# Moving the two layer-norm transposes out of the three-bank ring into the spare columns of the score banks

A Trainium2 kernel in raw Bass, reviewed for correctness before it was run.

## The reference

~~~python
import numpy as np
import jax
import jax.numpy as jnp
def _softmax(x, axis=-1):
    return jax.nn.softmax(x, axis=axis)
def _gelu(x):
    return jax.nn.gelu(x, approximate=True)
def _silu(x):
    return jax.nn.silu(x)
def _sigmoid(x):
    return jax.nn.sigmoid(x)
def _layernorm(x, axis=-1, eps=1e-05):
    m = jnp.mean(x, axis=axis, keepdims=True)
    v = jnp.var(x, axis=axis, keepdims=True)
    return (x - m) / jnp.sqrt(v + eps)
def _scatter_add(tgt, idx, src, axis=0):
    return tgt.at[idx].add(src)
def _segment_sum(src, seg, n):
    return jax.ops.segment_sum(src, seg, n)
kernel_name = 'mk_xattn_ffn_d1_seqx_r4_7d5f06'
def setup_inputs(seed: int=0):
    np.random.seed(seed)
    _w = jnp.asarray
    def _rec_inputs():
        import jax
        import jax.numpy as jnp
        _rk = jax.random.key(seed)
        x = -0.0002928 + 1 * jax.random.normal(jax.random.fold_in(_rk, 1), (32, 256, 256), jnp.float32)
        _lenS = 256 - jax.random.randint(jax.random.fold_in(_rk, 7), (32,), 0, max(1, 256 // 4) + 1, jnp.int32)
        _lenS2 = 256 - jax.random.randint(jax.random.fold_in(_rk, 8), (32,), 0, max(1, 256 // 4) + 1, jnp.int32)
        _ctx_1024P = jax.random.normal(jax.random.fold_in(_rk, 11), (32, 16, 256), jnp.float32)
        _ctx_1024c = jax.random.dirichlet(jax.random.fold_in(_rk, 511), 0.3 * jnp.ones((16,), jnp.float32), (32, 256))
        _ctx_1024t = jnp.einsum('bsk,bkd->bsd', _ctx_1024c, _ctx_1024P)
        _ctx_1024t = _ctx_1024t * jax.lax.rsqrt(jnp.mean(jnp.square(_ctx_1024t)) + 1e-12) * 0.953939
        ctx_1024 = -1.39393e-06 + 0.999914 * (_ctx_1024t + 0.3 * jax.random.normal(jax.random.fold_in(_rk, 611), (32, 256, 256), jnp.float32))
        _validS = jnp.arange(256)[None, :] < _lenS[:, None]
        _validS2 = jnp.arange(256)[None, :] < _lenS2[:, None]
        _causal = jnp.tril(jnp.ones((256, 256), dtype=bool))
        mask_BxS2_bf0 = jnp.logical_not(jnp.ones((32, 256), dtype=bool))
        return (x, ctx_1024, mask_BxS2_bf0)
    x, ctx_1024, mask_BxS2_bf0 = _rec_inputs()
    def _L0_xattn_setup():
        import jax, jax.numpy as jnp
        import numpy as np
        DIM = 256
        HEADS = 16
        DIM_HEAD = 64
        INNER = HEADS * DIM_HEAD
        B, N = (2, 512)
        SCALE = DIM_HEAD ** (-0.5)
        key = jax.random.key(seed)
        ks = jax.random.split(key, 9)
        s_in = 1.0 / np.sqrt(DIM)
        s_inner = 1.0 / np.sqrt(INNER)
        return {'q': jax.random.normal(ks[0], (B, N, DIM), jnp.float32), 'k': jax.random.normal(ks[1], (B, N, DIM), jnp.float32), 'v': jax.random.normal(ks[2], (B, N, DIM), jnp.float32), 'Wq': jax.random.normal(ks[3], (DIM, INNER), jnp.float32) * s_in, 'Wk': jax.random.normal(ks[4], (DIM, INNER), jnp.float32) * s_in, 'Wv': jax.random.normal(ks[5], (DIM, INNER), jnp.float32) * s_in, 'Wo': jax.random.normal(ks[6], (INNER, DIM), jnp.float32) * s_inner, 'bo': jax.random.normal(ks[7], (DIM,), jnp.float32) * s_inner, 'mask': jnp.zeros((B, N), dtype=bool)}
    _L0_xattn_all = _L0_xattn_setup()
    _L0_xattn_in = {k: v for k, v in _L0_xattn_all.items() if k in ('Wq', 'Wk', 'Wv', 'Wo', 'bo')}
    del _L0_xattn_all
    def _L0_ffn_setup():
        import jax, jax.numpy as jnp
        import numpy as np
        B, K, D = (128, 32, 256)
        E = 32
        H = int(D * 0.25)
        def _rsqrt_uniform(key, shape, d):
            bound = d ** (-0.5)
            return jax.random.uniform(key, shape, jnp.float32, -bound, bound)
        key = jax.random.key(seed)
        ks = jax.random.split(key, 7)
        return {'x': jax.random.normal(ks[0], (B, K, D), jnp.float32), 'router_w': _rsqrt_uniform(ks[1], (E, D), D), 'router_b': _rsqrt_uniform(ks[2], (E,), D), 'weights1': _rsqrt_uniform(ks[3], (E, D, H), H), 'bias1': _rsqrt_uniform(ks[4], (E, H), H), 'weights2': _rsqrt_uniform(ks[5], (E, H, D), D), 'bias2': _rsqrt_uniform(ks[6], (E, D), D)}
    _L0_ffn_all = _L0_ffn_setup()
    _L0_ffn_in = {k: v for k, v in _L0_ffn_all.items() if k in ('router_w', 'router_b', 'weights1', 'bias1', 'weights2', 'bias2')}
    del _L0_ffn_all
    return {'x': x, 'ctx_1024': ctx_1024, 'mask_BxS2_bf0': mask_BxS2_bf0, 'L0_xattn_Wq': _L0_xattn_in['Wq'], 'L0_xattn_Wk': _L0_xattn_in['Wk'], 'L0_xattn_Wv': _L0_xattn_in['Wv'], 'L0_xattn_Wo': _L0_xattn_in['Wo'], 'L0_xattn_bo': _L0_xattn_in['bo'], 'L0_ffn_router_w': _L0_ffn_in['router_w'], 'L0_ffn_router_b': _L0_ffn_in['router_b'], 'L0_ffn_weights1': _L0_ffn_in['weights1'], 'L0_ffn_bias1': _L0_ffn_in['bias1'], 'L0_ffn_weights2': _L0_ffn_in['weights2'], 'L0_ffn_bias2': _L0_ffn_in['bias2']}
def reference(x, ctx_1024, mask_BxS2_bf0, L0_xattn_Wq, L0_xattn_Wk, L0_xattn_Wv, L0_xattn_Wo, L0_xattn_bo, L0_ffn_router_w, L0_ffn_router_b, L0_ffn_weights1, L0_ffn_bias1, L0_ffn_weights2, L0_ffn_bias2):
    import jax
    import jax.numpy as jnp
    def _L0_xattn_ref(q, k, v, Wq, Wk, Wv, Wo, bo, mask):
        import jax, jax.numpy as jnp
        import numpy as np
        DIM = 256
        HEADS = 16
        DIM_HEAD = 64
        INNER = HEADS * DIM_HEAD
        B, N = (2, 512)
        SCALE = DIM_HEAD ** (-0.5)
        b, n, _ = q.shape
        h, d = (HEADS, DIM_HEAD)
        def split_heads(x):
            return x.reshape(b, n, h, d).transpose(0, 2, 1, 3)
        qh = split_heads(q @ Wq)
        kh = split_heads(k @ Wk)
        vh = split_heads(v @ Wv)
        dots = jnp.einsum('bhid,bhjd->bhij', qh, kh) * SCALE
        mask_value = -jnp.finfo(dots.dtype).max
        dots = jnp.where(mask[:, None, None, :], mask_value, dots)
        causal = jnp.triu(jnp.ones((n, n), dtype=bool), k=1)
        dots = jnp.where(causal[None, None, :, :], mask_value, dots)
        attn = jax.nn.softmax(dots, axis=-1)
        out = jnp.einsum('bhij,bhjd->bhid', attn, vh)
        out = out.transpose(0, 2, 1, 3).reshape(b, n, h * d)
        return out @ Wo + bo
    def _L0_ffn_ref(x, router_w, router_b, weights1, bias1, weights2, bias2):
        import jax, jax.numpy as jnp
        import numpy as np
        B, K, D = (128, 32, 256)
        E = 32
        H = int(D * 0.25)
        def _rsqrt_uniform(key, shape, d):
            bound = d ** (-0.5)
            return jax.random.uniform(key, shape, jnp.float32, -bound, bound)
        b, k, d = x.shape
        x_flat = x.reshape(-1, d)
        n = x_flat.shape[0]
        logits = x_flat @ router_w.T + router_b
        routed_idx = jnp.argmax(logits, axis=-1)
        def expert_mlp(w1, b1, w2, b2):
            h = jax.nn.relu(x_flat @ w1 + b1)
            return jax.nn.relu(h @ w2 + b2)
        y_all = jax.vmap(expert_mlp)(weights1, bias1, weights2, bias2)
        out_flat = y_all[routed_idx, jnp.arange(n)]
        return out_flat.reshape(b, k, d)
    x = x + _L0_xattn_ref(_layernorm(x, axis=-1), ctx_1024, ctx_1024, L0_xattn_Wq, L0_xattn_Wk, L0_xattn_Wv, L0_xattn_Wo, L0_xattn_bo, mask_BxS2_bf0)
    x = x + _L0_ffn_ref(_layernorm(x, axis=-1), L0_ffn_router_w, L0_ffn_router_b, L0_ffn_weights1, L0_ffn_bias1, L0_ffn_weights2, L0_ffn_bias2)
    return x
_drawn_inputs = setup_inputs
def setup_inputs(seed=0):
    import zlib
    import numpy as np
    out = dict(_drawn_inputs(seed))
    spreads = {}
    factors = {'L0_ffn_bias1': 6.571}
    for name, (base, spread) in spreads.items():
        noise = np.random.default_rng([zlib.crc32(name.encode()), seed]).standard_normal(out[name].shape)
        drawn = base * np.exp(spread * noise) if base else spread * noise
        out[name] = jnp.asarray(drawn.astype(out[name].dtype))
    for name, factor in factors.items():
        out[name] = (out[name] * factor).astype(out[name].dtype)
    return out
~~~

## The kernel before

This version passed the check below.

Parts that the change does not touch are left out, as marked.

~~~python
from contextlib import ExitStack
import concourse.bass as bass
from concourse import mybir
ALU = mybir.AluOpType
ACT = mybir.ActivationFunctionType
AX = mybir.AxisListType
F32 = mybir.dt.float32
F16 = mybir.dt.float16
F32R = mybir.dt.float32r
BF16 = mybir.dt.bfloat16
I32 = mybir.dt.int32
U32 = mybir.dt.uint32
U8 = mybir.dt.uint8
P = 128
EPS = 1e-5
MASKED = -2.0 ** 122
def wait_apart(eng, passed, sem, value):
    eng.wait_ge(sem, value)
    if not isinstance(value, int):
        eng.sem_inc(passed, 1)
def attention_moe(nc, x, ctx, mask, Wq, Wk, Wv, Wo, bo, router_w, router_b, w1, b1, w2, b2, out):
    B, N, D = x.shape
    INNER = Wq.shape[1]
    DH = 64
    H = INNER // DH
    E = router_w.shape[1]
    HID = w1.shape[2]
    SCALE = DH ** -0.5
    TT = N // P
    KD = D // P
    NT = B * TT
    PAIRS = H // 2
    U = 16
    W = 8
    NP = B * N // P // 2 + E // 2
    NET = 2 * NP
    NROW = NET * P
    ROW = D + 4
    NOBODY = float(1 << 20)
    assert TT == 2 and KD == 2 and H == 16 and HID == 64 and E == 32
    with ExitStack() as es:
        phase = ExitStack()
        def kept(name, shape, dt=F32):
            return es.enter_context(nc.sbuf_tensor(name, shape, dt))
        def sb(name, shape, dt=F32):
            return phase.enter_context(nc.sbuf_tensor(name, shape, dt))
        def ps(name, *banks):
            return es.enter_context(nc.psum_tensor(name, [P, *banks, 512], F32))
        def sem(name):
            return es.enter_context(nc.semaphore(name))
# ... lines 51 to 62 left out
        RAW = {n: W2R[:, 8 * i:8 * i + 8, :].rearrange("p e d -> p (e d)")
               for i, n in enumerate("qkvo")}
        lists = nc.dram_tensor("lists", [NROW, ROW], F32).ap()
# ... lines 66 to 78 left out
        QT = sb("QT", [P, PAIRS, N])
        KT = sb("KT", [P, PAIRS, N])
        V = sb("V", [P, TT, INNER])
        Sm = sb("Sm", [P, 4, 2, 384])
        PT = sb("PT", [P, 2, 3 * 512])
# ... lines 84 to 87 left out
        MK = sb("MK", [P, 384], BF16)
# ... lines 89 to 93 left out
        OH = sb("OH", [P, TT, E], BF16)
# ... lines 95 to 187 left out
        s_rs2 = sem("rstd2_chain")
        s_xn2 = sem("xn2_ready")
        s_x2t_pe = sem("x2t_in_psum")
        s_x2t = sem("x2t_ready")
        s_lg_pe = sem("logits_in_psum")
        s_lg = sem("logits_read")
# ... lines 194 to 200 left out
        s_own = sem("owners_known")
        s_lrow = sem("list_rows_known")
        s_pad = sem("pad_ready")
        s_cleared = sem("first_lists_cleared")
        s_cleared2 = sem("later_lists_cleared")
        s_scat = [sem(f"rows_listed{i}") for i in range(TT)]
        s_w1r = sem("w1_in")
        s_w2r = sem("w2_in")
        QUADS = PAIRS // 2
        PIECES = ((("v2", 0), ("xt", 1), ("wo", -1)),
                  (("v3", 0), ("q0", 1), ("q1", 1), ("q2", 1)),
                  (("x2", -1), ("k0", 1), ("lg", -1), ("v0", 1), ("k1", 1)),
                  (("v1", 1), ("k2", 1), ("q3", 1), ("k3", 1)))
        FIRST = ("xt", "q0", "k0", "q1", "k1", "v0", "v1")
        FIRST_BANK = {name: (n - 7) % 3 for n, name in enumerate(FIRST)}
        FIRST_0 = (("v2", 0), ("q2", 0), ("k2", 0), ("q3", 0), ("k3", 0), ("xt", 1))
        def pieces(s, prev, nxt):
            if s == 0 and not prev:
                return FIRST_0
            return [(name, off) for name, off in PIECES[s] if (off >= 0 or prev) and (off <= 0 or nxt)]
        def banks(count):
            return [(n - count) % 3 for n in range(max(count, 3))]
        def bank_of(s, name, prev, nxt):
            names = [n for n, off in pieces(s, prev, nxt)]
            return banks(len(names))[names.index(name)]
        def emptied(name, b):
            if name[0] == "q":
                return s_q, 4 * b + int(name[1]) + 1
            if name[0] == "k":
                return s_k, 4 * b + int(name[1]) + 1
            if name == "v2":
                return s_v2, b + 1
            if name[0] == "v":
                return s_v, 3 * b + min(int(name[1]), 2) + 1
            if name == "xt":
                return s_xt, b + 1
            if name == "x2":
                return s_x2t, b + 1
            if name == "wo":
                return s_x1, b + 1
            return s_lg, b + 1
        xv = x.rearrange("b (t p) d -> b p t d", p=P)
        cv = ctx.rearrange("b (k p) n -> b p k n", p=P)
        PARTS = {"qa": slice(0, N), "ka": slice(0, N), "qb": slice(N, INNER), "kb": slice(N, INNER),
                 "va": slice(0, 512), "vb": slice(512, INNER)}
        SOURCE = {"q": Wq, "k": Wk, "v": Wv}
        def raw(part):
            return RAW[part[0]].rearrange("p (k n) -> p k n", k=KD)[:, :, PARTS[part]]
        def hi(part):
            return Wh[part[0]][:, :, PARTS[part]]
        def lo(part):
            return Wl[part[0]][:, :, PARTS[part]]
        def flat(t):
            return t[:].rearrange("p a b -> p (a b)")
        def G(b, s):
            return QUADS * b + s + 1
        def later(b, s, nxt):
            if s < QUADS:
                return b, s
            return (b + 1, s - QUADS) if nxt else None
        block = phase.enter_context(nc.Block(no_gpsimd_drain=True))
        @block.sync
        def _(sp):
# ... lines 264 to 296 left out
            def clear(part, done):
                rows = lists[part * (NROW // 8):(part + 1) * (NROW // 8), :].rearrange("(t p) r -> p t r", p=P)
                sp.dma_start(rows, pad[:].unsqueeze(1).broadcast_to([P, NET // 8, ROW])).then_inc(done, 16)
            sp.wait_ge(s_mkok, 1)
            sp.wait_ge(s_fold, 3)
# ... lines 302 to 310 left out
            sp.dma_start(ctx_in[:], cv[2]).then_inc(s_ctx, 16)
            sp.dma_start(W1R[:], w1.rearrange("e (p c) h -> p e (c h)", c=KD)).then_inc(s_w1r, 16)
            sp.wait_ge(s_wo_lo, 2)
            sp.wait_ge(s_vlo, 2)
# ... lines 315 to 328 left out
        def _(pool):
# ... lines 330 to 342 left out
            def lo_ctx(b):
                wait_apart(pool, s_passed, s_ct_hi, b + 1)
                nc.gpsimd.tensor_tensor(flat(CTl), flat(ctx_in), flat(CTh), ALU.subtract).then_inc(s_ct, 1)
            nc.gpsimd.memset(ident[:], 1.0).then_inc(s_ident, 1)
            nc.gpsimd.memset(minus_half[:], -0.5).then_inc(s_ident, 1)
            pool.wait_ge(s_ident, 2)
# ... lines 349 to 382 left out
            for i, part in enumerate(("va", "vb")):
                pool.wait_ge(s_wsplit, list(PARTS).index(part) + 1)
                nc.gpsimd.tensor_tensor(lo(part), raw(part), hi(part), ALU.subtract).then_inc(s_vlo, 1)
            def add_bias(b):
                wait_apart(pool, s_passed, s_res, 16 * b + 16)
# ... lines 388 to 423 left out
            with pool.Fori(5, B - 2) as b:
                iteration(b, True, True, True)
            iteration(B - 2, True, True, False)
            iteration(B - 1, True, True, False, False)
            listed(B - 2)
            root2(B - 1)
            listed(B - 1)
        @block.tensor
        def _(pe):
            def transposes(dst, src):
                for k in range(KD):
                    for it in range(TT):
                        last = nc.tensor.transpose(dst[:, k * N + it * P:k * N + (it + 1) * P],
                                                   src[:, it, k * P:(k + 1) * P], ident[:])
                return last
            def split3(dst, Ah, Al, Xh, Xl, ks):
                n = 0
                for a, z in ((Ah, Xh), (Ah, Xl), (Al, Xh)):
                    for k in ks:
                        last = nc.tensor.matmul(dst, a(k), z(k), start=(n == 0), stop=(n == 3 * len(ks) - 1))
                        n += 1
                return last
            def qk_chunk(name, b, dst):
                w, c = name[0], int(name[1])
                src_h, src_l = (XTh, XTl) if w == "q" else (CTh, CTl)
                if c == 0:
                    pe.wait_ge(s_ct if w == "k" else s_xt, b + 1)
                for i in range(2):
                    cols = slice((2 * c + i) * P, (2 * c + i + 1) * P)
                    last = split3(dst[:, i * N:(i + 1) * N], lambda k: Wh[w][:, k, cols], lambda k: Wl[w][:, k, cols],
                                  lambda k: src_h[:, k, :], lambda k: src_l[:, k, :], range(KD))
                last.then_inc(s_q_pe if w == "q" else s_k_pe, 1)
            def v_chunk(name, b, dst):
                i = int(name[1])
                jt, half = i % 2, i // 2
                rows, cols = slice(jt * P, (jt + 1) * P), slice(half * 512, half * 512 + 512)
                split3(dst[:, :], lambda k: CTh[:, k, rows], lambda k: CTl[:, k, rows],
                       lambda k: Wh["v"][:, k, cols], lambda k: Wl["v"][:, k, cols], range(KD)).then_inc(s_v_pe, 1)
            def wo(b, dst, pairs=range(PAIRS)):
                if isinstance(b, int) and b == 0:
                    pe.wait_ge(s_wo_lo, 2)
                pe.wait_ge(s_o, G(b, pairs[-1] // 2))
                for it in range(TT):
                    rows = slice(it * P, (it + 1) * P)
                    for a, z in ((OTh, Woh), (OTh, Wol), (OTl, Woh)):
                        for t in pairs:
                            last = nc.tensor.matmul(dst[:, it * D:(it + 1) * D], a[:, t, rows], z[:, t, :],
                                                    start=(it == 0 and a is OTh and z is Woh and t == 0),
                                                    stop=(a is OTl and t == PAIRS - 1), skip_group_check=True)
                if pairs[-1] == PAIRS - 1:
                    last.then_inc(s_wo_pe, 1)
            def logits(b, dst):
                pe.wait_ge(s_x2t, b + 1)
                for it in range(TT):
                    for k in range(KD):
                        last = nc.tensor.matmul(dst[:, it * E:(it + 1) * E], X2T[:, k, it * P:(it + 1) * P],
                                                rwT[:, k, :], start=(k == 0), stop=(k == KD - 1))
                last.then_inc(s_lg_pe, 1)
            def ranks(b, now):
                dst = psS[:, 0, 3 * P:4 * P]
                pe.wait_ge(s_sm, now)
                pe.wait_ge(s_oh, b + 1)
                for o, terms in ((0, ((upto, 0),)), (E, ((upto, 1), (ones_h, 0))),
                                 (2 * E, ((ones_h, 0), (ones_h, 1)))):
                    for n, (m, t) in enumerate(terms):
                        last = nc.tensor.matmul(dst[:, o:o + E], m[:], OH[:, t, :], start=(n == 0),
                                                stop=(n == len(terms) - 1))
                last.then_inc(s_pf_pe, 1)
            def xt(b, dst):
                pe.wait_ge(s_xn, 2 * b + 2)
                last = transposes(dst, xn)
                last.then_inc(s_xt_pe, 1)
            def scores(b, s, i, between=None):
                p = 2 * s + i
                for n, (it, o) in enumerate((((0, 0), (1, P)), ((1, P), (0, 0)))[i]):
                    if n and between:
                        between()
                    for side in range(2):
                        rows = slice(DH * side, DH * side + DH)
                        last = nc.tensor.matmul(psS[:, 2 * i + side, o:o + (it + 1) * P], QT[rows, p, it * P:(it + 1) * P],
                                                KT[rows, p, 0:(it + 1) * P], start=True, stop=True)
                last.then_inc(s_sc, 1)
            def scores_may_start(b, s, first=False):
# ... lines 507 to 510 left out
            def last_in(b, s, prev, nxt):
                if s > 0:
                    before = [(name, b + off) for name, off in pieces(s - 1, prev, nxt)]
                elif prev:
                    before = [(name, b - 1 + off) for name, off in pieces(QUADS - 1, prev, True)]
                else:
                    before = [(name, b) for name in FIRST]
                return dict(zip(banks(len(before)), before))
            def first_ready(b, s, prev, nxt):
# ... lines 520 to 532 left out
            def probs_t(b, s, part):
                for n in (range(0, 4), range(4, 12))[part]:
                    i, side, src = n // 6, n // 3 % 2, (2 * P, 0, P)[n % 3]
                    for h in range(2):
                        o, rows = 768 * h + n * DH, slice(DH * h, DH * h + DH)
                        last = nc.tensor.transpose(ring[:, o:o + DH], Sm[rows, 2 * (s % 2) + i, side, src:src + P],
                                                   ident[rows, rows])
                last.then_inc(s_pt_pe if part else s_pt_half, 1)
            def values(b, s, first=False):
                if not first:
# ... lines 543 to 546 left out
                if s == 2:
                    pe.wait_ge(s_v, 3 * b + 3)
                    pe.wait_ge(s_v2, b + 1)
                blocks_of = PT[:, s % 2, :].rearrange("p (h n c) -> p n h c", h=2, c=DH)
                for i in range(2):
                    for t in range(TT):
                        for side in range(2):
                            h = 2 * (2 * s + i) + side
                            q = 6 * i + 3 * side
                            blocks = (slice(q + 1, q + 3), slice(q, q + 1))[t]
                            last = nc.tensor.matmul(psO[DH * side:DH * side + DH, i * N + t * P:(i + 1) * N],
                                                    V[:, t, DH * h:DH * h + DH], blocks_of[:, blocks, :, :],
                                                    start=(t == 0), stop=(t == 1))
                last.then_inc(s_o_pe, 1)
            def piece(name, b, dst):
                if name[0] in "qk":
                    qk_chunk(name, b, dst)
                elif name[0] == "v":
                    v_chunk(name, b, dst)
                elif name == "lg":
                    logits(b, dst)
                elif name == "x2":
                    pe.wait_ge(s_xn2, 2 * b + 2)
                    transposes(dst, xn2).then_inc(s_x2t_pe, 1)
                elif name == "wo":
                    wo(b, dst)
                else:
                    xt(b, dst)
            def busy(count):
                for _ in range(count):
                    nc.tensor.matmul(psS[:, 2, :], Wh["q"][:, 0, 0:P], Wh["q"][:, 0, 0:512], start=True, stop=True)
            def iteration(b, prev, nxt):
                for s in range(QUADS):
                    ahead = later(b, s + 1, nxt)
                    if ahead:
                        if s == 0 and prev and not (isinstance(b, int) and b == 1):
                            pe.wait_ge(s_pf, b - 1)
                        scores_may_start(*ahead)
                        scores(*ahead, 0, lambda: first_ready(b, s, prev, nxt))
                        probs_t(b, s, 0)
                        scores(*ahead, 1, lambda: second_ready(b, s, prev, nxt))
                        probs_t(b, s, 1)
                    else:
                        first_ready(b, s, prev, nxt)
                        probs_t(b, s, 0)
                        second_ready(b, s, prev, nxt)
                        probs_t(b, s, 1)
                    if s > 0:
                        values(b, s - 1, not prev and s == 1)
                    elif prev:
                        values(b - 1, QUADS - 1)
                    now = pieces(s, prev, nxt)
                    for n, (name, off) in enumerate(now):
                        if n < 3:
                            pe.wait_ge(s_pt, 3 * G(b, s) - 2 + n)
                        else:
                            pe.wait_ge(*emptied(now[n - 3][0], b + now[n - 3][1]))
                        piece(name, b + off, psR[:, banks(len(now))[n], :])
                        if s == QUADS - 1 and prev and n == 0:
                            ranks(b - 1, 8 * G(*ahead))
            pe.wait_ge(s_ident, 3)
            for _ in range(22):
                nc.tensor.matmul(psO[:, 0:P], ident[:], ident[:], start=True, stop=True)
            need = {"q0": (s_wlo, 1), "k0": (s_wlo, 2), "q1": (s_wlo, 3), "k1": (s_wlo, 4), "v0": (s_vlo, 1)}
            for n, name in enumerate(FIRST):
                dst = psR[:, FIRST_BANK[name], :]
                if n >= 3:
                    pe.wait_ge(*emptied(FIRST[n - 3], 0))
                if name in need:
                    pe.wait_ge(*need[name])
                piece(name, 0, dst)
                if name == "xt":
                    for _ in range(6):
                        nc.tensor.matmul(psO[:, 0:P], ident[:], ident[:], start=True, stop=True)
                if name == "k0":
                    scores_may_start(0, 0, True)
                    scores(0, 0, 0)
                    scores(0, 0, 1)
            pe.wait_ge(s_small, 80)
            pe.wait_ge(s_vlo, 2)
            iteration(0, False, True)
            iteration(1, True, True)
            with pe.Fori(2, B - 1) as b:
                iteration(b, True, True)
            iteration(B - 1, True, False)
            ranks(B - 2, 8 * G(B - 1, QUADS - 1))
            pe.wait_ge(s_pt, 3 * G(B - 1, QUADS - 1) - 2)
            wo(B - 1, psR[:, 0, :], range(0, 4))
            values(B - 1, QUADS - 1)
            wo(B - 1, psR[:, 0, :], range(4, 6))
            wo(B - 1, psR[:, 0, :], range(6, PAIRS))
            busy(12)
            pe.wait_ge(s_xn2, 2 * B)
            transposes(psR[:, 1, :], xn2).then_inc(s_x2t_pe, 1)
            busy(2)
            logits(B - 1, psR[:, 2, :])
            busy(6)
            ranks(B - 1, 8 * G(B - 1, QUADS - 1))
            busy(12)
        def act_read(name, b, bank):
            src = psR[:, bank, :]
            if name[0] in "qk":
                c = int(name[1])
                pe_done, done, T = (s_q_pe, s_q, QT) if name[0] == "q" else (s_k_pe, s_k, KT)
                nc.scalar.wait_ge(pe_done, 4 * b + c + 1)
                nc.scalar.activation(T[:, 2 * c:2 * c + 2, :].rearrange("p a n -> p (a n)"), src[:, :], ACT.Copy
                                     ).then_inc(done, 1)
            elif name == "v2":
                nc.scalar.wait_ge(s_v_pe, 4 * b + 3)
                nc.scalar.activation(V[:, 0, 512:1024], src[:, :], ACT.Copy).then_inc(s_v2, 1)
            elif name == "xt":
                nc.scalar.wait_ge(s_xt_pe, b + 1)
                nc.scalar.activation(flat(XTh), src[:, :], ACT.Copy).then_inc(s_xt_hi, 1)
            elif name == "x2":
                nc.scalar.wait_ge(s_x2t_pe, b + 1)
                nc.scalar.activation(X2T.rearrange("p a n -> p (a n)"), src[:, :], ACT.Copy).then_inc(s_x2t, 1)
        def dve_read(name, b, bank):
            src = psR[:, bank, :]
            if name[0] == "v":
                i = int(name[1])
                nc.vector.wait_ge(s_v_pe, 4 * b + i + 1)
                nc.vector.tensor_copy(V[:, i % 2, 512 * (i // 2):512 * (i // 2) + 512], src[:, :]).then_inc(s_v, 1)
            elif name == "xt":
                nc.vector.wait_ge(s_xt_hi, b + 1)
                nc.vector.tensor_tensor(flat(XTl), src[:, :], flat(XTh), ALU.subtract).then_inc(s_xt, 1)
            elif name == "lg":
                nc.vector.wait_ge(s_lg_pe, b + 1)
                for it in range(TT):
                    last = nc.vector.tensor_tensor(lg[:, it, :], src[:, it * E:(it + 1) * E], rb_b[:], ALU.add)
                last.then_inc(s_lg, 1)
        @block.scalar
        def _(act):
            def probs_out(b, s, count):
                act.wait_ge(s_pt_pe, G(b, s))
                if not isinstance(b, int) or G(b, s) > 2:
                    act.wait_ge(s_o_pe, G(b, s) - 2)
                for k in banks(count)[:3]:
                    nc.scalar.activation(PT[:, s % 2, 512 * k:512 * k + 512], psR[:, k, :], ACT.Copy).then_inc(s_pt, 1)
            def exps(b, s, i, side):
                for it, o in ((0, 0), (1, P)):
# ... lines 687 to 691 left out
            def hi_o(b, s):
                act.wait_ge(s_o_pe, G(b, s))
                if s == 0 and not (isinstance(b, int) and b == 0):
                    act.wait_ge(s_wo_pe, b)
                nc.scalar.activation(OTh[:, 2 * s:2 * s + 2, :].rearrange("p a n -> p (a n)"), psO[:, :], ACT.Copy
                                     ).then_inc(s_o_hi, 1)
            def hi_ctx(b):
                wait_apart(act, s_passed, s_fold, 3 * b + 3)
                if not isinstance(b, int) or b > 0:
                    act.wait_ge(s_v_pe, 4 * b)
                nc.scalar.activation(flat(CTh), flat(ctx_in), ACT.Copy).then_inc(s_ct_hi, 1)
            def iteration(b, prev, nxt):
                for s in range(QUADS):
                    ahead = later(b, s + 1, nxt)
                    here = pieces(s, prev, nxt)
                    def read(*names):
                        for name, off in here:
                            if name in names:
                                act_read(name, b + off, bank_of(s, name, prev, nxt))
                    def exp(i, side):
                        if ahead:
                            exps(*ahead, i, side)
                    if s == 2 or (s == 1 and prev):
                        exp(0, 0)
                    probs_out(b, s, len(here))
                    if s == 0:
                        if prev:
                            hi_o(b - 1, QUADS - 1)
                            exp(0, 0)
                            exp(0, 1)
                            read("xt")
                            exp(1, 0)
                            exp(1, 1)
                            read("v2")
                        else:
                            exp(0, 0)
                            read("v2", "q2")
                            exp(0, 1)
                            read("k2")
                            exp(1, 0)
                            read("q3")
                            exp(1, 1)
                            read("k3", "xt")
                            act.wait_ge(s_w[6], 16)
                            nc.scalar.activation(flat(Woh), RAW["o"], ACT.Copy).then_inc(s_wo_hi, 1)
                    if s == 1:
                        if not prev:
                            exp(0, 0)
                        exp(0, 1)
                        exp(1, 0)
                        exp(1, 1)
                        read("q0")
                        hi_o(b, 0)
                        if nxt:
                            hi_ctx(b + 1)
                        read("q1", "q2")
                    if s == 2:
                        read("x2")
                        exp(0, 1)
                        exp(1, 0)
                        read("k0")
                        exp(1, 1)
                        hi_o(b, 1)
                        read("k1")
                    if s == 3:
                        exp(0, 0)
                        exp(0, 1)
                        exp(1, 0)
                        exp(1, 1)
                        read("k2")
                        hi_o(b, 2)
                        read("q3", "k3")
            act.dma_start(maskrow[:], mask[0].partition_broadcast(P)).then_inc(s_mask, 16)
            def hi_part(part):
                i = list(PARTS).index(part)
                act.wait_ge(s_w[i], 16)
                nc.scalar.activation(hi(part), raw(part), ACT.Copy).then_inc(s_wsplit, 1)
            hi_part("qa")
            act_read("xt", 0, FIRST_BANK["xt"])
            hi_ctx(0)
            hi_part("ka")
            hi_part("qb")
            act_read("q0", 0, FIRST_BANK["q0"])
            hi_part("kb")
            act_read("k0", 0, FIRST_BANK["k0"])
            hi_part("va")
            hi_part("vb")
            for i in range(2):
                for side in range(2):
                    exps(0, 0, i, side)
                if i == 0:
                    act_read("q1", 0, FIRST_BANK["q1"])
            act_read("k1", 0, FIRST_BANK["k1"])
            iteration(0, False, True)
            with act.Fori(1, B - 1) as b:
                iteration(b, True, True)
            iteration(B - 1, True, False)
            hi_o(B - 1, QUADS - 1)
            act_read("x2", B - 1, 1)
        @block.vector
        def _(dve):
            def stats1(b):
                wait_apart(dve, s_passed, s_x, 16 * b + 16)
                for it in range(TT):
                    nc.vector.bn_stats(bst[:, it, :], x_in[:, it, :]).then_inc(s_ln, 1)
                wait_apart(dve, s_passed, s_ln, 4 * b + 2)
                for it in range(TT):
                    nc.vector.bn_aggr(mv[:, it, :], bst[:, it, :]).then_inc(s_ln, 1)
# ... lines 800 to 804 left out
            def apply1(b):
                dve.wait_ge(s_rs, 2 * b + 2)
                for it in range(TT):
                    nc.vector.tensor_scalar(xn[:, it, :], x_in[:, it, :],
                                            mv[:, it, 0:1], rstd[:, it:it + 1], ALU.subtract, ALU.mult
                                            ).then_inc(s_xn, 1)
            def residual(b, bank):
# ... lines 812 to 826 left out
            def apply2(b):
                dve.wait_ge(s_rs2, 2 * b + 2)
                for it in range(TT):
                    nc.vector.tensor_scalar(xn2[:, it, :], stg[:, it, 0:D], stg[:, it, D:D + 1],
                                            stg[:, it, D + 1:D + 2], ALU.subtract, ALU.mult).then_inc(s_xn2, 1)
            def largest(b):
                wait_apart(dve, s_passed, s_lg, b + 1)
# ... lines 834 to 849 left out
            CH = 9
# ... lines 851 to 868 left out
            def tiles_next(b):
                dve.wait_ge(s_rk, CH * b + 4)
                nc.vector.tensor_scalar(nxt_t[:], run_t[:], taken[:, 0:1], None, ALU.add)
                nc.vector.scalar_tensor_tensor(out=fresh[:], in0=run_t[:], scalar=taken[:, 0:1], in1=more_t[:],
                                               op0=ALU.add, op1=ALU.subtract).then_inc(s_rk, 1)
            def rows_next(b):
                dve.wait_ge(s_rk, CH * b + 5)
# ... lines 876 to 885 left out
            def rows_near(b):
                dve.wait_ge(s_rk, CH * b + 7)
                nc.vector.scalar_tensor_tensor(out=rank[:], in0=rank[:], scalar=float(P),
                                               in1=run_t[:].unsqueeze(1).broadcast_to([P, TT, E]),
                                               op0=ALU.is_lt, op1=ALU.mult)
                nc.vector.tensor_tensor(jump[:], last_t[:], cur[:], ALU.subtract).then_inc(s_rk, 1)
            def rows_all(b):
                dve.wait_ge(s_rk, CH * b + 8)
# ... lines 894 to 909 left out
            ROUTER_END = (rows_gap, rows_near, rows_all, rows_kept, row_places, row_numbers, fills)
            ROUTER = (largest, where_largest, expert_ids, one_hot, counted, tiles_over, tiles_more, tiles_run,
# ... lines 912 to 952 left out
            def lo_o(b, s):
                dve.wait_ge(s_o_hi, G(b, s))
                nc.vector.tensor_tensor(OTl[:, 2 * s:2 * s + 2, :].rearrange("p a n -> p (a n)"), psO[:, :],
                                        OTh[:, 2 * s:2 * s + 2, :].rearrange("p a n -> p (a n)"), ALU.subtract).then_inc(s_o, 1)
            def lo_wo(half):
                part = slice(1024 * half, 1024 * half + 1024)
# ... lines 959 to 961 left out
            def iteration(b, prev, prev2, nxt, more):
                for s in range(QUADS):
                    ahead = later(b, s + 1, nxt)
                    here = pieces(s, prev, nxt)
                    def read(*names):
                        for name, off in here:
                            if name in names:
# ... lines 969 to 978 left out
                    if s == 0:
# ... lines 980 to 987 left out
                        if nxt:
                            sum_ctx(b + 1)
                        route(prev2, b - 2, row_places)
                        if prev:
                            lo_o(b - 1, QUADS - 1)
                        route(prev2, b - 2, row_numbers)
                        if more and prev:
                            stats1(b + 2)
                        norm(0)
                        if prev:
                            read("xt")
                        norm(1)
                        route(prev2, b - 2, fills)
                        if not prev:
                            read("xt")
                            lo_wo(0)
                            stats1(b + 2)
                        elif more:
                            apply1(b + 2)
                        if nxt:
                            first_key(b + 1)
                    if s == 1:
                        if prev:
                            residual(b - 1, bank_of(0, "wo", prev, nxt))
                        mask(0, 0)
                        mask(0, 1)
# ... lines 1014 to 1017 left out
                        norm(0)
                        read("v3")
                        norm(1)
                        lo_o(b, 0)
                        if prev:
                            apply2(b - 1)
                        else:
                            lo_wo(1)
                            apply1(b + 2)
# ... lines 1027 to 1042 left out
                    if s == 3:
# ... lines 1044 to 1049 left out
                        norm(0)
                        read("v1")
                        route(prev, b - 1, counted)
                        route(prev, b - 1, tiles_over)
# ... lines 1054 to 1059 left out
            def lo_part(part):
                dve.wait_ge(s_wsplit, list(PARTS).index(part) + 1)
                nc.vector.tensor_tensor(lo(part), raw(part), hi(part), ALU.subtract).then_inc(s_wlo, 1)
            stats1(0)
            apply1(0)
            sum_ctx(0)
            dve.wait_ge(s_const, 16)
            first_key(0)
            mask_of(0)
            halve_of(0)
            lo_part("qa")
            dve_read("xt", 0, FIRST_BANK["xt"])
            lo_part("ka")
            lo_part("qb")
            lo_part("kb")
            masked(0, 0, 0, 0)
            masked(0, 0, 0, 1)
            masked(0, 0, 1, 0)
            masked(0, 0, 1, 1)
            stats1(1)
            apply1(1)
            normalised(0, 0, 0)
            dve_read("v0", 0, FIRST_BANK["v0"])
            normalised(0, 0, 1)
            dve_read("v1", 0, FIRST_BANK["v1"])
            iteration(0, False, False, True, True)
            iteration(1, True, False, True, True)
# ... lines 1087 to 1095 left out
            apply2(B - 1)
            dve_read("lg", B - 1, 2)
            for stage in ROUTER:
                stage(B - 1)
# ... lines 1100 to 1102 left out
        XS = [kept(f"XS{u}", [P, 2, ROW]) for u in range(U)]
        XH = [kept(f"XH{u}", [P, 2, D]) for u in range(W)]
        W1 = [kept(f"W1_{u}", [P, 2, KD * HID]) for u in range(W)]
        XHT = [kept(f"XHT{u}", [P, 2, KD, P]) for u in range(W)]
        HT = [kept(f"HT{u}", [HID + 1, 2, P]) for u in range(W)]
        Y = [kept(f"Y{u}", [P, 2, D]) for u in range(U)]
# ... lines 1109 to 1133 left out
        BEGUN = 3
        def slot(u):
            return slice(P * (u // 2 % 2), P * (u // 2 % 2) + P)
        with nc.Block(no_gpsimd_drain=True) as block2:
# ... lines 1138 to 1163 left out
            def _(dve):
                dve.wait_ge(s_te_pe, 1)
                nc.vector.tensor_copy(own_row[:], psR[0:1, 1, 0:P]).then_inc(s_or, 1)
                dve.wait_ge(s_or, 1)
                nc.vector.tensor_scalar(tile_row[:], own_row[:], E - 1, None, ALU.bitwise_and).then_inc(s_row, 1)
# ... lines 1169 to 1185 left out
                AHEAD = 6
# ... lines 1187 to 1252 left out
            def _(pe):
                pe.wait_ge(s_own, B)
                nc.tensor.transpose(psR[0:1, 1, 0:P], owner[:], ident[:]).then_inc(s_te_pe, 1)
                pe.wait_ge(s_row, 1)
                def turn(i, u, free=True):
# ... lines 1258 to 1318 left out
_INS = ["x", "ctx_1024", "mask_BxS2_bf0", "L0_xattn_Wq", "L0_xattn_Wk", "L0_xattn_Wv", "L0_xattn_Wo", "L0_xattn_bo",
        "L0_ffn_router_w", "L0_ffn_router_b", "L0_ffn_weights1", "L0_ffn_bias1", "L0_ffn_weights2", "L0_ffn_bias2"]
def kernel(**inputs):
# ... lines 1322 to 1326 left out
    for name in _INS:
# ... lines 1328 to 1332 left out
        args.append(nc.dram_tensor(f"in_{name}", a.shape, mybir.dt.from_np(a.dtype), kind="ExternalInput").ap())
    shape = inputs["x"].shape
    args.append(nc.dram_tensor("out_0", shape, F32, kind="ExternalOutput").ap())
# ... lines 1336 to 1339 left out
~~~

## The change

The transposes of `xn` and `xn2` no longer take turns in the `psR` ring. Each becomes eight 64-row transposes into columns 384 to 511 of the four `psS` banks, which the scores leave free. The two row halves go to different banks so that they can run side by side. ScalarE and VectorE collect the four quarters through one strided view, `turned`, and the ring has fewer pieces to schedule around.

~~~diff
--- before.py
+++ after.py
@@ -206,15 +206,15 @@
         s_scat = [sem(f"rows_listed{i}") for i in range(TT)]
         s_w1r = sem("w1_in")
         s_w2r = sem("w2_in")
         QUADS = PAIRS // 2
-        PIECES = ((("v2", 0), ("xt", 1), ("wo", -1)),
+        PIECES = ((("v2", 0), ("wo", -1)),
                   (("v3", 0), ("q0", 1), ("q1", 1), ("q2", 1)),
-                  (("x2", -1), ("k0", 1), ("lg", -1), ("v0", 1), ("k1", 1)),
+                  (("k0", 1), ("lg", -1), ("v0", 1), ("k1", 1)),
                   (("v1", 1), ("k2", 1), ("q3", 1), ("k3", 1)))
-        FIRST = ("xt", "q0", "k0", "q1", "k1", "v0", "v1")
-        FIRST_BANK = {name: (n - 7) % 3 for n, name in enumerate(FIRST)}
-        FIRST_0 = (("v2", 0), ("q2", 0), ("k2", 0), ("q3", 0), ("k3", 0), ("xt", 1))
+        FIRST = ("q0", "k0", "q1", "k1", "v0", "v1")
+        FIRST_BANK = {name: (n - 6) % 3 for n, name in enumerate(FIRST)}
+        FIRST_0 = (("v2", 0), ("q2", 0), ("k2", 0), ("q3", 0), ("k3", 0))
         def pieces(s, prev, nxt):
             if s == 0 and not prev:
                 return FIRST_0
             return [(name, off) for name, off in PIECES[s] if (off >= 0 or prev) and (off <= 0 or nxt)]
@@ -231,12 +231,8 @@
             if name == "v2":
                 return s_v2, b + 1
             if name[0] == "v":
                 return s_v, 3 * b + min(int(name[1]), 2) + 1
-            if name == "xt":
-                return s_xt, b + 1
-            if name == "x2":
-                return s_x2t, b + 1
             if name == "wo":
                 return s_x1, b + 1
             return s_lg, b + 1
         xv = x.rearrange("b (t p) d -> b p t d", p=P)
@@ -429,13 +425,15 @@
             root2(B - 1)
             listed(B - 1)
         @block.tensor
         def _(pe):
-            def transposes(dst, src):
-                for k in range(KD):
-                    for it in range(TT):
-                        last = nc.tensor.transpose(dst[:, k * N + it * P:k * N + (it + 1) * P],
-                                                   src[:, it, k * P:(k + 1) * P], ident[:])
+            def transposes(src):
+                for it in range(TT):
+                    for k in range(KD):
+                        for h in range(2):
+                            rows = slice(DH * h, DH * h + DH)
+                            last = nc.tensor.transpose(psS[:, 2 * it + h, 3 * P + DH * k:3 * P + DH * k + DH],
+                                                       src[rows, it, k * P:(k + 1) * P], ident[rows, rows])
                 return last
             def split3(dst, Ah, Al, Xh, Xl, ks):
                 n = 0
                 for a, z in ((Ah, Xh), (Ah, Xl), (Al, Xh)):
@@ -488,12 +486,14 @@
                     for n, (m, t) in enumerate(terms):
                         last = nc.tensor.matmul(dst[:, o:o + E], m[:], OH[:, t, :], start=(n == 0),
                                                 stop=(n == len(terms) - 1))
                 last.then_inc(s_pf_pe, 1)
-            def xt(b, dst):
+            def xt(b):
                 pe.wait_ge(s_xn, 2 * b + 2)
-                last = transposes(dst, xn)
-                last.then_inc(s_xt_pe, 1)
+                transposes(xn).then_inc(s_xt_pe, 1)
+            def x2(b):
+                pe.wait_ge(s_xn2, 2 * b + 2)
+                transposes(xn2).then_inc(s_x2t_pe, 1)
             def scores(b, s, i, between=None):
                 p = 2 * s + i
                 for n, (it, o) in enumerate((((0, 0), (1, P)), ((1, P), (0, 0)))[i]):
                     if n and between:
@@ -564,18 +564,13 @@
                 elif name[0] == "v":
                     v_chunk(name, b, dst)
                 elif name == "lg":
                     logits(b, dst)
-                elif name == "x2":
-                    pe.wait_ge(s_xn2, 2 * b + 2)
-                    transposes(dst, xn2).then_inc(s_x2t_pe, 1)
-                elif name == "wo":
+                else:
                     wo(b, dst)
-                else:
-                    xt(b, dst)
             def busy(count):
                 for _ in range(count):
-                    nc.tensor.matmul(psS[:, 2, :], Wh["q"][:, 0, 0:P], Wh["q"][:, 0, 0:512], start=True, stop=True)
+                    nc.tensor.matmul(psS[:, 2, 0:3 * P], Wh["q"][:, 0, 0:P], Wh["q"][:, 0, 0:3 * P], start=True, stop=True)
             def iteration(b, prev, nxt):
                 for s in range(QUADS):
                     ahead = later(b, s + 1, nxt)
                     if ahead:
@@ -590,8 +585,12 @@
                         first_ready(b, s, prev, nxt)
                         probs_t(b, s, 0)
                         second_ready(b, s, prev, nxt)
                         probs_t(b, s, 1)
+                    if s == 0 and nxt:
+                        xt(b + 1)
+                    if s == 2 and prev:
+                        x2(b - 1)
                     if s > 0:
                         values(b, s - 1, not prev and s == 1)
                     elif prev:
                         values(b - 1, QUADS - 1)
@@ -606,19 +605,19 @@
                             ranks(b - 1, 8 * G(*ahead))
             pe.wait_ge(s_ident, 3)
             for _ in range(22):
                 nc.tensor.matmul(psO[:, 0:P], ident[:], ident[:], start=True, stop=True)
+            xt(0)
+            for _ in range(6):
+                nc.tensor.matmul(psO[:, 0:P], ident[:], ident[:], start=True, stop=True)
             need = {"q0": (s_wlo, 1), "k0": (s_wlo, 2), "q1": (s_wlo, 3), "k1": (s_wlo, 4), "v0": (s_vlo, 1)}
             for n, name in enumerate(FIRST):
                 dst = psR[:, FIRST_BANK[name], :]
                 if n >= 3:
                     pe.wait_ge(*emptied(FIRST[n - 3], 0))
                 if name in need:
                     pe.wait_ge(*need[name])
                 piece(name, 0, dst)
-                if name == "xt":
-                    for _ in range(6):
-                        nc.tensor.matmul(psO[:, 0:P], ident[:], ident[:], start=True, stop=True)
                 if name == "k0":
                     scores_may_start(0, 0, True)
                     scores(0, 0, 0)
                     scores(0, 0, 1)
@@ -634,16 +633,15 @@
             wo(B - 1, psR[:, 0, :], range(0, 4))
             values(B - 1, QUADS - 1)
             wo(B - 1, psR[:, 0, :], range(4, 6))
             wo(B - 1, psR[:, 0, :], range(6, PAIRS))
-            busy(12)
-            pe.wait_ge(s_xn2, 2 * B)
-            transposes(psR[:, 1, :], xn2).then_inc(s_x2t_pe, 1)
-            busy(2)
+            busy(16)
+            x2(B - 1)
+            busy(3)
             logits(B - 1, psR[:, 2, :])
-            busy(6)
+            busy(8)
             ranks(B - 1, 8 * G(B - 1, QUADS - 1))
-            busy(12)
+            busy(16)
         def act_read(name, b, bank):
             src = psR[:, bank, :]
             if name[0] in "qk":
                 c = int(name[1])
@@ -653,23 +651,26 @@
                                      ).then_inc(done, 1)
             elif name == "v2":
                 nc.scalar.wait_ge(s_v_pe, 4 * b + 3)
                 nc.scalar.activation(V[:, 0, 512:1024], src[:, :], ACT.Copy).then_inc(s_v2, 1)
-            elif name == "xt":
-                nc.scalar.wait_ge(s_xt_pe, b + 1)
-                nc.scalar.activation(flat(XTh), src[:, :], ACT.Copy).then_inc(s_xt_hi, 1)
-            elif name == "x2":
-                nc.scalar.wait_ge(s_x2t_pe, b + 1)
-                nc.scalar.activation(X2T.rearrange("p a n -> p (a n)"), src[:, :], ACT.Copy).then_inc(s_x2t, 1)
+        turned = psS[:, :, 3 * P:4 * P].rearrange("p a (k c) -> p k a c", k=KD)
+        def quarters(t):
+            return t.rearrange("p k (a c) -> p k a c", c=DH)
+        def act_xt(b):
+            nc.scalar.wait_ge(s_xt_pe, b + 1)
+            nc.scalar.activation(quarters(XTh), turned, ACT.Copy).then_inc(s_xt_hi, 1)
+        def act_x2(b):
+            nc.scalar.wait_ge(s_x2t_pe, b + 1)
+            nc.scalar.activation(quarters(X2T), turned, ACT.Copy).then_inc(s_x2t, 1)
+        def dve_xt(b):
+            nc.vector.wait_ge(s_xt_hi, b + 1)
+            nc.vector.tensor_tensor(quarters(XTl), turned, quarters(XTh), ALU.subtract).then_inc(s_xt, 1)
         def dve_read(name, b, bank):
             src = psR[:, bank, :]
             if name[0] == "v":
                 i = int(name[1])
                 nc.vector.wait_ge(s_v_pe, 4 * b + i + 1)
                 nc.vector.tensor_copy(V[:, i % 2, 512 * (i // 2):512 * (i // 2) + 512], src[:, :]).then_inc(s_v, 1)
-            elif name == "xt":
-                nc.vector.wait_ge(s_xt_hi, b + 1)
-                nc.vector.tensor_tensor(flat(XTl), src[:, :], flat(XTh), ALU.subtract).then_inc(s_xt, 1)
             elif name == "lg":
                 nc.vector.wait_ge(s_lg_pe, b + 1)
                 for it in range(TT):
                     last = nc.vector.tensor_tensor(lg[:, it, :], src[:, it * E:(it + 1) * E], rb_b[:], ALU.add)
@@ -718,9 +719,10 @@
                         if prev:
                             hi_o(b - 1, QUADS - 1)
                             exp(0, 0)
                             exp(0, 1)
-                            read("xt")
+                            if nxt:
+                                act_xt(b + 1)
                             exp(1, 0)
                             exp(1, 1)
                             read("v2")
                         else:
@@ -730,9 +732,10 @@
                             read("k2")
                             exp(1, 0)
                             read("q3")
                             exp(1, 1)
-                            read("k3", "xt")
+                            read("k3")
+                            act_xt(b + 1)
                             act.wait_ge(s_w[6], 16)
                             nc.scalar.activation(flat(Woh), RAW["o"], ACT.Copy).then_inc(s_wo_hi, 1)
                     if s == 1:
                         if not prev:
@@ -745,9 +748,10 @@
                         if nxt:
                             hi_ctx(b + 1)
                         read("q1", "q2")
                     if s == 2:
-                        read("x2")
+                        if prev:
+                            act_x2(b - 1)
                         exp(0, 1)
                         exp(1, 0)
                         read("k0")
                         exp(1, 1)
@@ -766,9 +770,9 @@
                 i = list(PARTS).index(part)
                 act.wait_ge(s_w[i], 16)
                 nc.scalar.activation(hi(part), raw(part), ACT.Copy).then_inc(s_wsplit, 1)
             hi_part("qa")
-            act_read("xt", 0, FIRST_BANK["xt"])
+            act_xt(0)
             hi_ctx(0)
             hi_part("ka")
             hi_part("qb")
             act_read("q0", 0, FIRST_BANK["q0"])
@@ -786,9 +790,9 @@
             with act.Fori(1, B - 1) as b:
                 iteration(b, True, True)
             iteration(B - 1, True, False)
             hi_o(B - 1, QUADS - 1)
-            act_read("x2", B - 1, 1)
+            act_x2(B - 1)
         @block.vector
         def _(dve):
             def stats1(b):
                 wait_apart(dve, s_passed, s_x, 16 * b + 16)
@@ -993,14 +997,14 @@
                         route(prev2, b - 2, row_numbers)
                         if more and prev:
                             stats1(b + 2)
                         norm(0)
-                        if prev:
-                            read("xt")
+                        if prev and nxt:
+                            dve_xt(b + 1)
                         norm(1)
                         route(prev2, b - 2, fills)
                         if not prev:
-                            read("xt")
+                            dve_xt(b + 1)
                             lo_wo(0)
                             stats1(b + 2)
                         elif more:
                             apply1(b + 2)
@@ -1067,9 +1071,9 @@
             first_key(0)
             mask_of(0)
             halve_of(0)
             lo_part("qa")
-            dve_read("xt", 0, FIRST_BANK["xt"])
+            dve_xt(0)
             lo_part("ka")
             lo_part("qb")
             lo_part("kb")
             masked(0, 0, 0, 0)
~~~

## The check

The check is the build for the chip, then a run in the instruction-level simulator with its race detector on. The run must end, and the outputs must be finite and agree with the reference within bounds. The ways it can end:

A. it passes
B. a data race: two accesses to the same memory (SBUF, PSUM or DRAM) that nothing orders, a PSUM bank conflict among them
C. a semaphore race: a wait that different increments can meet, or an increment or clear that is not ordered with a wait and can change what the wait sees
D. deadlock or hang: instructions wait on each other for ever, whether the build finds the cycle, the simulator stops, or the run times out
E. NaN or inf turns up in an output or on the way
F. wrong values: finite, but they differ from the reference by more than the check allows
G. a read of memory that was never written or still holds another tile's data, or an access out of bounds
H. the build refuses the kernel: no space, an operand or instruction that the hardware rules do not allow, or a check of the builder such as low-precision accumulation
I. the chip stops the program with an error

## The review, before the run

**Layout.** Transpose (it, k, h) writes bank `2 * it + h`, columns `3 * P + DH * k`. `turned` reads these as (k, a, c), and `quarters` views the destination as token = 64a + c, so the two agree. All 4 × 128 columns are written before they are read. Three free dimensions fit both readers. The identity block `ident[rows, rows]` follows `probs_t`. `quarters` calls `t.rearrange` without `[:]`; `X2T` was already used that way, but for `XTh` it is a small build risk.

**Ring.** `FIRST` has six names on banks 0,1,2,0,1,2. `FIRST_0` has five, on 1,2,0,1,2. Slot s=0 now has `v2` on bank 1 and `wo` on bank 2, the layout the last iteration already used. Bank 0 has no piece there. Its `probs_out` read precedes the `v2` read on ScalarE, so waiting on `s_v2` would cover it. In the last iteration s=2 holds only `lg`. `logits` waits on `s_x2t`, which ScalarE raises after `probs_out`.

**XTh/XTl reuse.** In iteration 0, `xt(1)` now precedes `q2` and `q3` of batch 0. ScalarE reads `q3` (`s_q_pe` ≥ 4) before `act_xt(b + 1)`, and VectorE follows `s_xt_hi`. Safe.

**Bytes in columns 384–511.**
- `x2(b - 1)` at s=2 follows `q0` of b+1 at s=1, which waits on `s_xt`.
- `ranks(b - 1)` at s=3 follows `logits`, which waits on `s_x2t`.
- The next `xt` follows `pe.wait_ge(s_pf, b - 1)`.
- The final `x2` waits on `s_xn2`, raised after VectorE has read the previous ranks.

No bytes overlap.

**Counts and progress.** `s_xt_pe`, `s_xt_hi`, `s_xt`, `s_x2t_pe` and `s_x2t` still rise once per batch. `xt(b + 1)` needs `apply1(b + 1)` from an earlier slot, and `x2(b - 1)` needs `apply2(b - 1)` from VectorE's s=1. No cycle appears.

**Banks.** This is the weak place. The Trainium skill's PSUM page says that two engines on one bank and quadrant collide even at disjoint columns, so ordering must be per bank. The old code kept that rule. `ranks` has `pe.wait_ge(s_sm, now)` although its columns never meet the scores, and the `s_pf` wait stands before the s=0 scores that enter bank 0.

The new transposes have no such wait:

1. At s=0, PE runs `scores(*ahead, 1, ...)`, `probs_t(b, s, 1)`, then `xt(b + 1)`. The score increment releases the masking reads of banks 2 and 3, and those of banks 0 and 1 may also be running. `xt` writes all four banks after waiting only on `s_xn`, which was met long before. Nothing orders it after those reads; `s_sm` ≥ `8 * G(*ahead)` would. Iteration 0 already has this: `xt(1)` against the masking of group (0, 1).
2. The same holds for `x2(b - 1)` at s=2; `s_xn2` concerns the older batch's normalisation, not the new masks.
3. In the other direction, the s=1 scores write the `psS` banks before PE reaches `q0` and its `s_xt` wait. `act_xt` and `dve_xt` may still be reading `turned`. In steady state `dve_xt` comes after `norm(0)`, later than the masks that free the score columns.
4. In the tail, `x2(B - 1)` is followed by `busy(3)`, which writes `psS[:, 2, 0:3 * P]` while `act_x2(B - 1)` reads bank 2. Narrowing the columns avoids overwriting but keeps the bank shared.
5. `act_xt` can read a bank while VectorE masks scores from it, which is also a collision on the chip.

PE order cannot close these, because the other party is on another engine. The parts of `first_ready` and `second_ready` not shown run before the last score matmuls of banks 2 and 3, so they cannot cover the later masking reads.

Numerics are unchanged: the fp32 transposes give the same values, and the score groups are closed before a transpose clears any written-bits.

Least trusted: `xt(b + 1)` straight after the scores, without an `s_sm` wait.

A 13%, B 74%, C 2%, D 3%, E 1%, F 1%, G 1%, H 4%, I 1%.

Forecast: B.

## The result

The version failed with a data race.

~~~text
PsumBankConflict: PSUM bank conflict (core 0): PE WRITE(psS) and the earlier DVE READ(psS) both use PSUM bank 0, partitions 0-31, and nothing orders them: the earlier instruction is DVE instruction #51 and engine PE is only synchronized with DVE instructions through #48. Two engines may not access one 2048-byte PSUM bank within the same 32-partition quadrant at the same time, reads included and whether or not their bytes overlap (here partitions 0-127 on DVE and 0-127 on PE): the bank is one single-ported RAM per partition and the hardware does not arbitrate. On trn2 the NEFF runs to completion and NRT reports TRAINIUM_NC_ERROR_TYPE_PSUM_COLLISION (NRT_EXEC_COMPLETED_WITH_ERR, code 1004), a colliding read can return corrupted data and a colliding Activation or DVE write is mostly dropped; measured for every pairing of a PE write, an Activation read or write and a DVE read or write in one block, clean across quadrants and across banks. Order the two with a semaphore wait, or put them on different banks. (neuron-cc's scheduler fences such pairs, in a pass concourse does not run; Tile serializes the accesses to each PSUM bank.)
Prior Instruction I-2888 : DVE TENSOR_TENSOR_REDUCE_ADD_MIN out=[dt.float32@Sm_set+1664:[[3072, 128], [1, 256]], dt.float32@mneg_set+9:[[16, 128], [1, 1]]] in=[dt.float32@psS_set+128:[[2048, 128], [1, 256]], dt.bfloat16@MK_set+128:[[384, 128], [1, 256]], 300000000000000000000000000000000000000, -0.125] isa_opcode=174 verify=True op_name=TENSOR_TENSOR_REDUCE_ADD_MIN rd1_en=True subdim=0 shape=CustomDveShape.TTSS imm2=0.0 row=1 perf_max=0 stateful=False 
Current Instruction I-607 :  PE Matmult wait:S[xn_ready]>=4 out=[dt.float32@psS_set+384:[[2048, 128], [1, 64]]] in=[dt.float32@ident_set:[[128, 64], [1, 64]], dt.float32@xn_set:[[512, 64], [1, 128]]] start_tensor_calc=True stop_tensor_calc=True is_transpose=True tile_size=(64, 128) tile_position=(0, 0) 
~~~

## Why

**The two instructions.** The PE side waits on `xn_ready` ≥ 4. `xt(b)` waits with `pe.wait_ge(s_xn, 2 * b + 2)`, so this is `xt(1)`, which only `iteration(0, False, True)` calls, at s = 0. Its output starts at `psS` column 384 and is 64 wide. That is it = 0, k = 0, h = 0, the first of the eight transposes, in bank 0.

The DVE side reads `psS` from column 128, 256 wide, also in bank 0. It writes `Sm_set+1664`. With `Sm` shaped `[P, 4, 2, 384]`, 1664 = 2 × 768 + 128, so the slot is 2. `probs_t` indexes that slot as `2 * (s % 2) + i`, so s is odd and i = 0. At this point that is the masking of group (0, 1), side 0, it = 1.

**The order of events.** At s = 0 of iteration 0, PE issues `scores(*ahead, 0, ...)` for group (0, 1). Its `last.then_inc(s_sc, 1)` lets DVE start reading banks 0 and 1. PE goes on through `probs_t`, the second half of the scores and `probs_t` again, then reaches the added `xt(b + 1)`. The only wait there is `s_xn`, and `apply1(1)` met it in the DVE prologue, before `iteration(0, ...)`. PE is therefore ordered after DVE instruction #48 and not after #51, which reads bank 0. The columns, 128–383 and 384–447, do not meet, but the bank and the partitions do.

Before the change the transposes went to a `psR` bank, entered behind the ring's waits, so they shared no bank with the masking. `ranks`, which already wrote within columns 384–511 of bank 0, carries the missing guard: `pe.wait_ge(s_sm, now)`.

**Smallest repair the evidence supports (not run).** No repair is shown.
- Before the transposes, wait for the masking of the group ahead: `pe.wait_ge(s_sm, 8 * G(*ahead))` in front of `xt(b + 1)` at s = 0 and `x2(b - 1)` at s = 2. For `xt(1)` this is 8 × G(0, 1) = 16. By the count that `ranks` uses, this would order the reported pair; it is a real ordering, not a silencing.
- Before the scores at s = 1, when `nxt` holds, wait for `s_xt` ≥ b + 2. In the printed code the first visible `s_xt` wait at s = 1 is in `q0`, after those scores. Without it the scores can write banks that `act_xt` or `dve_xt` is still reading, unless the omitted body of `scores_may_start` prevents it.
- In the tail, remove `busy(3)` or put it after a wait on `s_x2t`. It writes bank 2 while `act_x2(B - 1)` may be reading it.

No matching wait is needed after `x2(b - 1)` inside an iteration: `logits` at s = 2 waits on `s_x2t` before the s = 3 scores. At the start, `q0` waits on `s_xt` before the first scores.

The smaller `FIRST` and `FIRST_0`, the bank arithmetic, the `turned` and `quarters` views and the narrower `busy` have nothing to do with the reported pair.

**Not settled.** The checker stopped at its first pair, so the `x2`, s = 1 and tail pairs are read from the code, not reported. The message does not say which wait brought PE to #48. Whether the `s_sm` waits can be added without a cycle depends on where DVE does its masking, which is partly in omitted lines. At s = 2, for example, all four masks must come before DVE waits for an exponential that ScalarE issues after `act_x2`. The values after a repair are not shown either.

## On a chip

Yes, whenever the two accesses overlap in time: the Trainium skill's PSUM page reports a PE write against a VectorE read of one bank and quadrant as `PSUM_COLLISION`, with the run ending in status 1004 and the colliding read mostly returning wrong data, disjoint columns included. Here the wrong data would be scores on their way into `Sm`; nothing shown measures this kernel on a chip, so how often the overlap would occur is unknown.

## The review in hindsight

The forecast was right, and the cause was named where the checker found it: "Iteration 0 already has this: `xt(1)` against the masking of group (0, 1)." The deciding step was to treat the free columns 384–511 as part of a shared bank, list the PE's waits before `xt(b + 1)`, and find only `s_xn`, "which was met long before". Comparing with `ranks`, which waits on `s_sm` though its columns never meet the scores, showed what was missing.

One real weakness is that the remedy is uneven. The review gives the `s_sm` wait for item 1 but no line for items 3 and 4, which that wait leaves open. It also stressed banks 2 and 3 and said, correctly, that banks 0 and 1 "may also be running", while the reported pair is on bank 0, released by the earlier half of the scores. Its small build doubt over `t.rearrange` is closed: the run reached the simulator.

## What to carry to other kernels

When a change moves a result into the spare columns of a PSUM bank that other engines read, order it per bank and quadrant, not per byte. List every engine that touches the bank, and find a wait both before the new write and after its readers. A wait on the new result's input need not order the write after the bank's other readers. An older user of the same spare columns often shows the guard that is needed, as `ranks` does with `s_sm`.
